# A change to a kernel

A Trainium2 kernel in raw Bass. Each change is traced through the code before it is run; then its result is given, and at the end why.

## The inputs

The reference program's inputs, by name, type and shape:

~~~text
x: float32 [625, 512]
src: int32 [20000]
dst: int32 [20000]
edge_type_2: int32 [20000]
L0_gnn_t0: float32 [1]
L0_gnn_mw1_0: float32 [512, 1024]
L0_gnn_mb1_0: float32 [1024]
L0_gnn_mlg_0: float32 [1024]
L0_gnn_mlb_0: float32 [1024]
L0_gnn_mw2_0: float32 [1024, 512]
L0_gnn_mb2_0: float32 [512]
L0_gnn_t1: float32 [1]
L0_gnn_mw1_1: float32 [512, 1024]
L0_gnn_mb1_1: float32 [1024]
L0_gnn_mlg_1: float32 [1024]
L0_gnn_mlb_1: float32 [1024]
L0_gnn_mw2_1: float32 [1024, 512]
L0_gnn_mb2_1: float32 [512]
L0_gnn_t2: float32 [1]
L0_gnn_mw1_2: float32 [512, 1024]
L0_gnn_mb1_2: float32 [1024]
L0_gnn_mlg_2: float32 [1024]
L0_gnn_mlb_2: float32 [1024]
L0_gnn_mw2_2: float32 [1024, 512]
L0_gnn_mb2_2: float32 [512]
L0_gnn_lng_1: float32 [512]
L0_gnn_lnb_1: float32 [512]
L0_gnn_lng_2: float32 [512]
L0_gnn_lnb_2: float32 [512]
L0_gnn_cw: float32 [1536, 512]
L0_gnn_cb: float32 [512]
L0_ffn_W_gate: float32 [512, 8]
L0_ffn_b_gate: float32 [8]
L0_ffn_W_thr: float32 [512, 1]
L0_ffn_b_thr: float32 [1]
L0_ffn_W_exp: float32 [8, 512, 512]
L0_ffn_b_exp: float32 [8, 512]
L1_gnn_Wq: float32 [2, 512, 512]
L1_gnn_bq: float32 [2, 512]
L1_gnn_Wk: float32 [2, 512, 512]
L1_gnn_Wv: float32 [2, 512, 512]
L1_gnn_Wo: float32 [2, 512, 512]
L1_gnn_bo: float32 [2, 512]
L1_gnn_W1: float32 [2, 64, 512]
L1_gnn_b1: float32 [2, 64]
L1_gnn_W2: float32 [2, 512, 64]
L1_gnn_b2: float32 [2, 512]
L1_gnn_g1: float32 [2, 512]
L1_gnn_beta1: float32 [2, 512]
L1_gnn_g2: float32 [2, 512]
L1_gnn_beta2: float32 [2, 512]
L1_gnn_ln_g: float32 [512]
L1_gnn_ln_b: float32 [512]
L1_ffn_gate_w: float32 [1, 512, 8]
L1_ffn_experts: float32 [8, 512, 512]
L2_gnn_basis1: float32 [30, 512, 512]
L2_gnn_att1: float32 [2, 30]
L2_gnn_gate_w1: float32 [2, 512, 1]
L2_gnn_root1: float32 [512, 512]
L2_gnn_bias1: float32 [512]
L2_gnn_basis2: float32 [30, 512, 512]
L2_gnn_att2: float32 [2, 30]
L2_gnn_gate_w2: float32 [2, 512, 1]
L2_gnn_root2: float32 [512, 512]
L2_gnn_bias2: float32 [512]
L2_ffn_router_w: float32 [512, 8]
L2_ffn_w1: float32 [8, 512, 64]
L2_ffn_b1: float32 [8, 64]
L2_ffn_w2: float32 [8, 64, 512]
L2_ffn_b2: float32 [8, 512]
L2_ffn_gamma: float32 [8, 512]
L2_ffn_beta: float32 [8, 512]
L3_gnn_W1: float32 [512, 512]
L3_gnn_b1: float32 [512]
L3_gnn_W2: float32 [512, 512]
L3_gnn_b2: float32 [512]
L3_ffn_gate_w: float32 [4, 512]
L3_ffn_thr_w: float32 [1, 512]
L3_ffn_fc1_w: float32 [4, 512, 512]
L3_ffn_lora_A: float32 [4, 512, 16]
L3_ffn_lora_B: float32 [4, 16, 512]
L3_ffn_fc2_w: float32 [4, 512, 512]
~~~

## The kernel

This version passes the check below. Parts that the changes do not touch are left out, as marked.

~~~python
from contextlib import ExitStack
import concourse.bass as bass
from concourse import mybir
from concourse.alu_op_type import AluOpType as ALU
ACT = mybir.ActivationFunctionType
AX = mybir.AxisListType
F32 = mybir.dt.float32
BF16 = mybir.dt.bfloat16
F32R = mybir.dt.float32r
FP16 = mybir.dt.float16
I32 = mybir.dt.int32
NODES = 625
P = 125
TILES = NODES // P
PADDED = 626
HALF = PADDED // 2
EDGES = 20000
CHUNKS = EDGES // P
D = 512
K = D // 128
# ... lines 21 to 27 left out
BIG = 1e30
class Semaphores:
    def __init__(self, nc, part):
        self.nc, self.part, self.known = nc, part, {}
# ... lines 32 to 35 left out
def accumulate(pe, out, pairs):
    for n, (lhsT, rhs) in enumerate(pairs):
        last = pe.matmul(out, lhsT, rhs, start=(n == 0), stop=(n == len(pairs) - 1))
    return last
def tile_of(columns, k, m):
    return columns[:, k, m * P:(m + 1) * P]
def halves(row):
    return row.rearrange("p (h n) -> p h n", h=2)
def spread(ap, n):
    return ap.unsqueeze(2).to_broadcast([ap.shape[0], ap.shape[1], n])
def count_edges(nc, b, t, load_next):
    S = Semaphores(nc, b.part)
    PS = b.psum
# ... lines 49 to 56 left out
    def sb(name, shape, dt=F32):
        return nc.alloc_sbuf_tensor(name, shape, dt)
# ... lines 59 to 72 left out
    pieces = []
# ... lines 74 to 280 left out
        last = pe.transpose(b.psum[:, bank, k * P:(k + 1) * P], b.XN[:, m, k * 128:(k + 1) * 128], b.ident[0:P, 0:P])
# ... lines 282 to 331 left out
def load_conv(sp, b, t, slot, done, layer, rows_free=None):
    W, V = b.W[slot], b.V[slot]
# ... lines 334 to 345 left out
def load_experts(sp, b, t, slot, done, weights, columns, rows, bias=None):
# ... lines 347 to 358 left out
def load_attention(sp, b, t, slot, done, layer):
    W, V = b.W[slot], b.V[slot]
# ... lines 361 to 404 left out
def conv(nc, b, t, layer, slot, loaded, loads, load_next):
    S = Semaphores(nc, b.part)
    PS = b.psum
    W, V = b.W[slot], b.V[slot]
# ... lines 409 to 432 left out
    own = [H2T[:, 2 + K, n * K:(n + 1) * K] for n in range(4)]
# ... lines 434 to 493 left out
    with nc.Block() as block:
# ... lines 495 to 505 left out
        def _(dve):
# ... lines 507 to 531 left out
            for c in range(K):
                bank = 4 * (c % 2)
# ... lines 534 to 546 left out
            for m in range(TILES):
                dve.wait_ge(S["up"], m + 1)
                bank = 2 * (m % 2)
# ... lines 550 to 557 left out
            for m in range(TILES):
# ... lines 559 to 561 left out
                else:
                    G = H1[:, m, 0:D]
# ... lines 564 to 585 left out
        def _(act):
# ... lines 587 to 593 left out
            def hidden_columns(m):
                act.wait_ge(S["mid_turned"], m + 1)
                for k in range(2 * K):
                    act.activation(H2T[:, k, m * P:(m + 1) * P], PS[:, 4 + k // 4, (k % 4) * P:(k % 4 + 1) * P], ACT.Relu,
                                   bias=cols["b"][:, k:k + 1], scale=cols["g"][:, k:k + 1]).then_inc(S["hidden"], 1)
# ... lines 599 to 617 left out
        def _(pe):
# ... lines 619 to 648 left out
            pe.wait_ge(loaded, loads)
# ... lines 650 to 709 left out
def threshold_gates_vector(dve, b, S, G, E, bias, cap):
# ... lines 711 to 719 left out
    dve.tensor_reduce(G["s"][:, :], lg[:, :, 0:E], AX.X, ALU.max).then_inc(S["gate"], 1)
    dve.wait_ge(S["gate"], 2)
    dve.tensor_tensor(lg[:, :, 0:E], lg[:, :, 0:E], spread(G["s"][:, :], E), ALU.subtract).then_inc(S["gate_shifted"], 1)
    dve.wait_ge(S["gate_exp"], 2)
    dve.tensor_reduce(G["s"][:, :], G["w"][:, :, :], AX.X, ALU.add).then_inc(S["gate"], 1)
    dve.tensor_scalar(G["t"][:, :], G["t"][:, :], 1.0, None, ALU.add).then_inc(S["gate"], 1)
    dve.wait_ge(S["gate"], 4)
    dve.reciprocal(G["s"][:, :], G["s"][:, :]).then_inc(S["gate"], 1)
    dve.reciprocal(G["t"][:, :], G["t"][:, :]).then_inc(S["gate"], 1)
    dve.wait_ge(S["gate"], 6)
    dve.tensor_tensor(G["w"][:, :, :], G["w"][:, :, :], spread(G["s"][:, :], E), ALU.mult).then_inc(S["gate"], 1)
    dve.tensor_scalar(G["t"][:, :], G["t"][:, :], cap, None, ALU.mult).then_inc(S["gate"], 1)
    dve.wait_ge(S["gate"], 8)
    dve.tensor_tensor(G["w"][:, :, :], G["w"][:, :, :], spread(G["t"][:, :], E), ALU.subtract).then_inc(S["gate"], 1)
    dve.wait_ge(S["gate"], 9)
    dve.tensor_scalar(G["w"][:, :, :], G["w"][:, :, :], 0.0, None, ALU.max).then_inc(S["gate"], 1)
    dve.wait_ge(S["gate"], 10)
    dve.tensor_reduce(G["s"][:, :], G["w"][:, :, :], AX.X, ALU.add).then_inc(S["gate"], 1)
    dve.wait_ge(S["gate"], 11)
    dve.scalar_tensor_tensor(G["t"][:, :], G["s"][:, :], 0.0, G["s"][:, :], ALU.is_equal, ALU.add).then_inc(S["gate"], 1)
    dve.wait_ge(S["gate"], 12)
    dve.reciprocal(G["t"][:, :], G["t"][:, :]).then_inc(S["gate"], 1)
    dve.wait_ge(S["gate"], 13)
    dve.tensor_tensor(G["w"][:, :, :], G["w"][:, :, :], spread(G["t"][:, :], E), ALU.mult).then_inc(S["gates"], 1)
def threshold_gates_scalar(act, b, S, G, E):
    act.wait_ge(S["gate_shifted"], 1)
    act.activation(G["w"][:, :, :], G["lg"][:, :, 0:E], ACT.Exp).then_inc(S["gate_exp"], 1)
    act.activation(G["t"][:, :], G["lg"][:, :, E], ACT.Exp, scale=-1.0).then_inc(S["gate_exp"], 1)
def logits_tensor(pe, b, S, weights, n):
    for m in range(TILES):
        last = accumulate(pe, b.psum[0:P, 7, m * n:(m + 1) * n],
                          [(tile_of(b.XT, k, m), weights[:, k, :]) for k in range(K)])
# ... lines 752 to 760 left out
def experts_vector(dve, b, S, w, first, end, E, parked=None):
    for n in range(first, end):
        e, m = divmod(n, TILES)
        if parked is not None and n < len(parked):
            dve.wait_ge(S["parked"], n + 1)
            product = parked[n]
        else:
            dve.wait_ge(S["expert"], n + 1)
            product = b.psum[0:P, n % EXPERT_BANKS, :]
        if n >= TILES:
            dve.wait_ge(S["expert_out"], n - TILES + 1)
        dve.scalar_tensor_tensor(b.X[:, m, :], product, w[:, m, e:e + 1], b.X[:, m, :],
                                 ALU.mult, ALU.add).then_inc(S["expert_out"], 1)
        if e == E - 1:
            dve.wait_ge(S["expert_out"], n + 1)
# ... lines 776 to 798 stand in the diff
        if e >= 2:
            act.wait_ge(S[used], steps * (e - 1))
        act.activation(self.w[0][:, e % 2, :], W[:, (e % 4) * K * D:(e % 4 + 1) * K * D], ACT.Copy).then_inc(S["w_high"], 1)
    def split_w_low(self, pool, S, W, e):
        pool.wait_ge(S["w_high"], e + 1)
# ... lines 804 to 810 stand in the diff
                                    for k in range(K) for px, pw in ((0, 0), (0, 1), (1, 0))])
def experts_tensor(pe, b, S, W, first, end, E, parked=0, parts=None):
    for n in range(first, end):
        e, m = divmod(n, TILES)
        if parts is None and e >= 4 and m == 0:
            pe.wait_ge(S[f"ring_in{e % 4}"], 16)
        before = n - EXPERT_BANKS
# ... lines 818 to 821 left out
        if parts is not None:
            parts.product(pe, b, S, b.psum[:, n % EXPERT_BANKS, :], e, m).then_inc(S["expert"], 1)
# ... lines 824 to 833 left out
def experts_sync(sp, b, S, t, weights, W, E, split=False):
    for e in range(4, E):
        if split:
            sp.wait_ge(S["w_low"], e - 3)
        else:
# ... lines 839 to 845 stand in the diff
    gate = b.U[slot][:, 0:K * (E + 1)].rearrange("p (k e) -> p k e", k=K)
    G = gate_buffers(b, E)
# ... lines 848 to 856 stand in the diff
        def _(pool):
            for e in range(E):
                parts.split_w_low(pool, S, W, e)
        @block.vector
        def _(dve):
            parts.split_x_low(dve, b, S)
            dve.wait_ge(loaded, loads)
            threshold_gates_vector(dve, b, S, G, E, V[0:P, 0:E + 1], 0.25)
            dve.wait_ge(S["gates"], 1)
            experts_vector(dve, b, S, G["w"], 0, TILES, E)
            dve.wait_ge(S["gates_turned"], 1)
            dve.tensor_copy(wT[:, 0:4 * P], b.psum[0:E, 5, 0:4 * P]).then_inc(S["gates_out"], 1)
            dve.tensor_copy(wT[:, 4 * P:], b.psum[0:E, 6, 0:P]).then_inc(S["gates_out"], 1)
            experts_vector(dve, b, S, G["w"], TILES, 2 * TILES, E)
            dve.wait_ge(S["expert_out"], 2 * TILES)
            for m in range(TILES):
# ... lines 873 to 879 stand in the diff
            act.wait_ge(loaded, loads)
            parts.split_w_high(act, S, W, 0)
# ... lines 882 to 887 stand in the diff
            pe.wait_ge(loaded, loads)
            logits_tensor(pe, b, S, gate, E + 1)
            experts_tensor(pe, b, S, W, 0, TILES, E, parts=parts)
            pe.wait_ge(S["gates"], 1)
            for m in range(TILES):
                last = pe.transpose(b.psum[0:E, 5 + m // 4, (m % 4) * P:(m % 4 + 1) * P], G["w"][:, m, :],
# ... lines 894 to 897 left out
            for m in range(TILES):
                if m >= 2:
                    pe.wait_ge(S["bias_out"], m - 1)
                pe.matmul(b.psum[0:P, 5 + m % 2, :], wT[:, m * P:(m + 1) * P], bias, start=True, stop=True
                          ).then_inc(S["bias"], 1)
            experts_tensor(pe, b, S, W, 2 * TILES, E * TILES, E, parts=parts)
def ffn_sinkhorn(nc, b, t, slot, loaded, loads, load_next):
    S = Semaphores(nc, b.part)
    E, ROUNDS = 8, 8
    TOP = NODES // E
    PICKS = -(-TOP // 8)
    SENTINELS = 8 * PICKS - TOP
    W = b.W[slot]
    PS = b.psum
# ... lines 912 to 917 left out
    WIDTH = NODES + SENTINELS
# ... lines 919 to 927 left out
    parts = Halves(b)
    with nc.Block() as block:
# ... lines 930 to 938 left out
        def _(dve):
# ... lines 940 to 943 left out
            for i in range(ROUNDS):
# ... lines 945 to 950 left out
                dve.tensor_reduce(rr[:, :], T2[:, :, :], AX.X, ALU.add).then_inc(S["bal"], 1)
# ... lines 952 to 966 left out
            dve.tensor_scalar(picked[:, :], rank[PICKS % 2][:, 0:NODES], -1.0, None, ALU.is_equal).then_inc(S["picked"], 1)
# ... lines 968 to 971 left out
            dve.tensor_reduce(rr[:, :], sel[:, :, :], AX.X, ALU.add).then_inc(S["comb"], 1)
            dve.scalar_tensor_tensor(w[:, :, :], T[:, :, :], 0.5, sel[:, :, :], ALU.is_gt, ALU.mult).then_inc(S["comb"], 1)
# ... lines 974 to 982 left out
        def _(act):
            parts.split_x_high(act, b, S)
            act.wait_ge(loaded, loads)
            for e in range(2):
                parts.split_w_high(act, S, W, e)
            for n in range(PARKED):
                act.wait_ge(S["expert"], n + 1)
                act.activation(parked[n], PS[0:P, n % EXPERT_BANKS, :], ACT.Copy).then_inc(S["parked"], 1)
# ... lines 991 to 996 left out
        def _(pe):
            pe.wait_ge(loaded, loads)
# ... lines 999 to 1014 left out
def attention(nc, b, t, layer, slot, loaded, loads, load_next, C, edged):
    S = Semaphores(nc, b.part)
    PS = b.psum
    HEADS, DH = 8, 64
    W, V = b.W[slot], b.V[slot]
    wq, wk, wv, wo = (W[:, n * K * D:(n + 1) * K * D].rearrange("p (k n) -> p k n", k=K) for n in range(4))
    w1 = V[:, 0:256].rearrange("p (k n) -> p k n", k=K)
    w2 = V[0:64, 256:768]
    ln_g, ln_b = V[0:P, 1024:1536], V[0:P, 1536:2048]
    cols = column_vectors(b, slot, [(n, K) for n in ("bq", "bo", "b2", "g1", "beta1", "g2", "beta2")] + [("b1", 1)])
# ... lines 1025 to 1034 stand in the diff
    top = b.sb("score_max", [P, ITEMS, 2])
    ntop = b.sb("minus_max", [P, ITEMS, 2])
# ... lines 1037 to 1047 stand in the diff
                bank = 2 * (c % 4)
                dve.wait_ge(S[product], c + 1)
                dve.scalar_tensor_tensor(halves(z[:, c, :]), PS[:, bank:bank + 2, 0:HALF], bias[:, c:c + 1],
                                         halves(b.XT[:, c, :]), ALU.add, ALU.add).then_inc(S[tag + "_sums"], 1)
            if c >= 1:
                dve.wait_ge(S[tag + "_sums"], c)
                dve.bn_stats(bs[:, c - 1, 0, :], z[:, c - 1, 0:HALF]).then_inc(S[tag + "_stats"], 1)
                dve.bn_stats(bs[:, c - 1, 1, :], z[:, c - 1, HALF:NODES]).then_inc(S[tag + "_stats"], 1)
# ... lines 1056 to 1067 left out
        dve.tensor_tensor(bv[:, 3, :], shift, bv[:, 3, :], ALU.subtract).then_inc(S[tag], 1)
# ... lines 1069 to 1072 left out
    def batch_norm_scalar(act, tag):
# ... lines 1074 to 1076 left out
        for c in range(1, K, 2):
            act.activation(b.XT[:, c, 0:NODES], z[:, c, 0:NODES], ACT.Identity, bias=bv[:, 3, c:c + 1],
                           scale=bv[:, 2, c:c + 1]).then_inc(S[tag + "_odd"], 1)
    with nc.Block() as block:
        @block.sync
        def _(sp):
# ... lines 1083 to 1088 stand in the diff
                    pool.tensor_scalar(ring[n % RING][:, e, :], ring[n % RING][:, e, :], inv[:, n, e:e + 1],
                                       edged[:, n // PAIRS:n // PAIRS + 1], ALU.mult, ALU.mult).then_inc(S["scaled"], 1)
            if layer == 1:
                for m in range(TILES):
                    pool.tensor_tensor(b.X[:, m, :], b.X[:, m, :], ln_b, ALU.add).then_inc(S["last_shift"], 1)
                pool.wait_ge(S["last_shift"], TILES)
                for m in range(TILES):
                    pool.wait_ge(S["last_norm"], m + 1)
# ... lines 1097 to 1137 stand in the diff
                    dve.wait_ge(S["scores"], n + 1)
                    if n >= RING:
                        dve.wait_ge(S["turned"], n - RING + 1)
                    for e in range(2):
                        dve.tensor_tensor_reduce(halves(ring[n % RING][:, e, :]), PS[0:P, 2 * e:2 * e + 2, 0:HALF],
                                                 halves(C[:, m, :]), 1.0, -3e38, ALU.add, ALU.max, top[:, n, e:e + 1]
# ... lines 1144 to 1153 left out
            if layer == 1:
                for step in range(TILES + 4):
# ... lines 1156 to 1163 left out
                    if 2 <= step <= TILES + 1:
                        m = step - 2
                        dve.wait_ge(S["last_gain"], m + 1)
                        dve.tensor_tensor(b.X[:, m, :], b.X[:, m, :], b.XN[:, m, :], ALU.add).then_inc(S["last_sum"], 1)
# ... lines 1168 to 1172 left out
        def _(act):
            def source_tiles(n):
                act.wait_ge(S["turned"], n + 1)
                if n >= 2:
                    act.wait_ge(S["pv"], n - 1)
                act.activation(pT[:, n % 2, :, 0:4, :].rearrange("p e s d -> p e (s d)"), PS[0:P, 4:6, 0:4 * P], ACT.Copy
                               ).then_inc(S["turned_first"], 1)
            def attended(m):
# ... lines 1181 to 1196 stand in the diff
                if n < ITEMS:
                    act.wait_ge(S["ntop"], n + 1)
                    for e in range(2):
                        act.activation(ring[n % RING][:, e, :], ring[n % RING][:, e, :], ACT.Exp,
                                       bias=ntop[:, n, e:e + 1], scale=1.0, accum_out=total[:, n, e:e + 1]
# ... lines 1202 to 1207 left out
            act.activation(halves(fT), PS[0:64, 0:2, 0:HALF], ACT.Relu, bias=cols["b1"][0:64, :]).then_inc(S["ff"], 1)
            batch_norm_scalar(act, "bn2")
            if layer == 1:
                for step in range(TILES + 4):
                    if step < TILES:
                        tile_root(act, b, S, "last", step)
                    if 1 <= step <= TILES:
                        m = step - 1
                        act.wait_ge(S["last_nmr"], m + 1)
                        act.activation(b.XN[:, m, :], PS[0:P, m, :], ACT.Identity, bias=b.nmr[:, m:m + 1],
                                       scale=b.rstd[:, m:m + 1]).then_inc(S["last_norm"], 1)
                    if 2 <= step <= TILES + 1:
                        tile_root(act, b, S, "pre", step - 2)
                    if step >= 4:
                        input_column(act, b, S, step - 4, 5 + (step - 4) % 3)
# ... lines 1223 to 1241 stand in the diff
                if n >= 1:
                    pe.wait_ge(S["scored"], 2 * n)
                for half in range(2):
                    for e in range(2):
                        rows = slice(DH * e, DH * e + DH)
                        last = pe.matmul(PS[0:P, 2 * e + half, 0:HALF], qT[rows, pair, m * P:(m + 1) * P],
                                         kT[rows, pair, half * HALF:(half + 1) * HALF], start=True, stop=True)
                last.then_inc(S["scores"], 1)
            def turn(n):
# ... lines 1251 to 1254 left out
                for e in range(2):
                    for s in range(TILES):
                        bank, at = (4 + e, s * P) if s < 4 else (6, e * P)
# ... lines 1258 to 1281 left out
            pe.wait_ge(S["padding"], 1)
# ... lines 1283 to 1311 left out
def relations(nc, b, t, layer, slot, loaded, loads, load_next, C2):
    S = Semaphores(nc, b.part)
    PS = b.psum
# ... lines 1315 to 1317 left out
    bias = b.V[slot][0:P, 0:D]
# ... lines 1319 to 1326 left out
    with nc.Block() as block:
# ... lines 1328 to 1335 left out
        def _(dve):
# ... lines 1337 to 1341 left out
            for m in range(TILES):
                dve.tensor_scalar(xg[:, 1, m, :], b.XN[:, m, :], g[:, m, 1:2], None, ALU.mult).then_inc(S["gated_1"], 1)
            for n in range(UNITS):
                dve.wait_ge(S["gathered"], n + 1)
                out, bank = gathered(n, 0)
                dve.tensor_copy(out, PS[0:64, bank, 0:HALF]).then_inc(S["y_low"], 1)
            dve.wait_ge(loaded, loads)
            for m in range(TILES):
                dve.wait_ge(S["sum"], m + 1)
                if layer == 0:
                    dve.tensor_tensor(xg[:, 0, m, :], PS[0:P, m, :], bias, ALU.add).then_inc(S["biased"], 1)
                else:
                    dve.tensor_tensor(xg[:, 0, m, :], PS[0:P, m, :], bias, ALU.add).then_inc(S["biased"], 1)
                    dve.wait_ge(S["biased"], m + 1)
                    dve.tensor_tensor(b.X[:, m, :], xg[:, 0, m, :], b.X[:, m, :], ALU.add).then_inc(S["added"], 1)
# ... lines 1357 to 1359 left out
        def _(act):
# ... lines 1361 to 1364 left out
            for m in range(TILES):
                act.activation(xg[:, 0, m, :], b.XN[:, m, :], ACT.Copy, scale=g[:, m, 0:1]).then_inc(S["gated_0"], 1)
            for n in range(UNITS):
                act.wait_ge(S["gathered"], n + 1)
                out, bank = gathered(n, 1)
                act.activation(out, PS[64:128, bank, 0:HALF], ACT.Copy).then_inc(S["y_high"], 1)
            if layer == 0:
                for m in range(TILES):
                    act.wait_ge(S["biased"], m + 1)
                    act.activation(b.XN[:, m, :], xg[:, 0, m, :], ACT.Relu).then_inc(S["x_rows"], 1)
                for m in range(TILES):
                    act.wait_ge(S["x_turned"], m + 1)
                    act.activation(b.XT[:, :, m * P:(m + 1) * P], PS[:, m, 0:K * P].rearrange("p (k n) -> p k n", k=K),
                                   ACT.Copy).then_inc(S["x_columns"], 1)
# ... lines 1379 to 1420 left out
def ffn_top2(nc, b, t, slot, loaded, loads, load_next):
    S = Semaphores(nc, b.part)
    PS = b.psum
    E = 8
# ... lines 1425 to 1440 left out
    fT = b.sb("hidden_columns", [128, K, PADDED])
# ... lines 1442 to 1455 left out
        slot = 2 + n % 2 if n < 2 * TILES else n % 4
        return 2 * slot, n - 1 if n < 2 * TILES + 2 else n - 3 if n >= 2 * TILES + 4 else 0
    with nc.Block() as block:
# ... lines 1459 to 1494 left out
        def _(dve):
# ... lines 1496 to 1534 left out
            for q in range(PAIRS):
                o = q % 2
                for m in range(TILES):
                    n = q * TILES + m
                    bank, _ = banks(n)
# ... lines 1540 to 1595 left out
        def _(act):
            def hidden_columns(c):
                act.wait_ge(S["hidden"], c + 1)
                bank = 2 * (c % 2)
# ... lines 1600 to 1607 left out
            for q in range(PAIRS):
# ... lines 1609 to 1611 left out
                for m in range(TILES):
                    for j in range(2):
                        act.activation(y[:, q % 2, m, j, :], y[:, q % 2, m, j, :], ACT.Identity,
                                       bias=nm[:, q % 2, m, j:j + 1], scale=ws[:, q % 2, m, j:j + 1]
# ... lines 1616 to 1618 left out
        def _(pe):
# ... lines 1620 to 1629 left out
            def expert_pair(q):
                pe.wait_ge(S["hidden_out"], q + 1)
                for m in range(TILES):
                    n = q * TILES + m
                    bank, left = banks(n)
# ... lines 1635 to 1671 left out
def isomorphism(nc, b, t, slot, loaded, loads, load_next):
    S = Semaphores(nc, b.part)
    PS = b.psum
# ... lines 1675 to 1680 left out
    fT = b.sb("hidden_columns", [128, K, PADDED])
    with nc.Block() as block:
# ... lines 1683 to 1686 left out
        def _(dve):
            dve.wait_ge(loaded, loads)
            for m in range(TILES):
                dve.tensor_tensor(b.X[:, m, :], b.X[:, m, :], b2, ALU.add).then_inc(S["b2"], 1)
# ... lines 1691 to 1695 left out
            for m in range(TILES):
                dve.wait_ge(S["down"], m + 1)
                dve.tensor_tensor(b.X[:, m, :], PS[0:P, m, :], b.X[:, m, :], ALU.add).then_inc(S["added"], 1)
# ... lines 1699 to 1701 left out
        def _(act):
            act.wait_ge(loaded, loads)
# ... lines 1704 to 1709 left out
        def _(pe):
# ... lines 1711 to 1717 left out
            pe.wait_ge(loaded, loads)
# ... lines 1719 to 1725 left out
            for m in range(TILES):
                accumulate(pe, PS[0:P, m, :], [(tile_of(fT, k, m), w2[:, k, :]) for k in range(K)]).then_inc(S["down"], 1)
# ... lines 1728 to 1732 left out
def ffn_lora(nc, b, t, slot, loaded, loads, out):
    S = Semaphores(nc, b.part)
    PS = b.psum
    E, R = 4, 16
# ... lines 1737 to 1741 left out
    G = gate_buffers(b, E)
    ROWS = E * R
    parts = Halves(b)
    EVEN_HALF = parts.x[0].shape[2] // 2
# ... lines 1746 to 1757 left out
    with nc.Block() as block:
        @block.sync
        def _(sp):
# ... lines 1761 to 1763 left out
            for m in range(TILES):
                sp.wait_ge(S["added"], m + 1)
                sp.dma_start(out[m * P:(m + 1) * P, :], b.X[:, m, :]).then_inc(S["stored"], 16)
            sp.wait_ge(S["stored"], 16 * TILES)
        @block.gpsimd
        def _(pool):
# ... lines 1770 to 1775 left out
            pool.wait_ge(loaded, loads)
# ... lines 1777 to 1784 left out
        def _(dve):
# ... lines 1786 to 1791 left out
            dve.tensor_copy(halves(wide_w), PS[:, 4:6, 0:EVEN_HALF]).then_inc(S["wide_out"], 1)
# ... lines 1793 to 1795 left out
            dve.wait_ge(S["low"], CHUNKS_H // 2)
# ... lines 1797 to 1805 left out
        def _(act):
            parts.split_x_high(act, b, S)
            act.wait_ge(loaded, loads)
# ... lines 1809 to 1811 left out
            for n in range(CHUNKS_H):
                act.wait_ge(S["hidden"], n + 1)
                if n >= K:
                    act.wait_ge(S["low"], (n - K) // 2 + 1)
                bank = 2 * (n % 2)
                act.activation(halves(hT[:, n % K, :]), PS[:, bank:bank + 2, 0:EVEN_HALF], ACT.Relu
                               ).then_inc(S["hidden_out"], 1)
                if n % K == K - 1 and n // K + 2 < E:
                    parts.split_w_high(act, S, W, n // K + 2, "hidden", K)
        @block.tensor
        def _(pe):
            pe.wait_ge(loaded, loads)
            logits_tensor(pe, b, S, gate, E + 1)
            def hidden(n):
# ... lines 1826 to 1832 stand in the diff
                    last = accumulate(pe, PS[:, 2 * (n % 2) + h, 0:EVEN_HALF],
                                      [(parts.w[pw][:, e % 2, k * D + c * 128:k * D + (c + 1) * 128],
                                        parts.x[px][:, k, h * EVEN_HALF:(h + 1) * EVEN_HALF])
                                       for k in range(K) for px, pw in ((0, 0), (0, 1), (1, 0))])
                last.then_inc(S["hidden"], 1)
            def low(pair):
# ... lines 1839 to 1845 left out
                last.then_inc(S["low"], 1)
# ... lines 1847 to 1878 left out
            for m in range(TILES):
                pe.wait_ge(S["low_columns"], 1 if (m + 1) * P <= EVEN_HALF else 2)
                pe.matmul(PS[0:P, PRODUCT_BANKS[m], :], lT[:, m * P:(m + 1) * P], up_fc2[:, :], start=True, stop=True
                          ).then_inc(S["product"], 1)
class Buffers:
    def __init__(self, nc):
        self.nc, self.part = nc, "all"
        sb = self.sb
        self.ident = sb("ident", [128, 128])
        self.ones = sb("ones", [128, 128])
        self.X = sb("X", [P, TILES, D])
        self.XN = sb("XN", [P, TILES, D])
        self.XT = sb("XT", [128, K, PADDED])
        self.CT = sb("CT", [P, TILES, PADDED])
        self.W = [sb(f"W{n}", [128, 4 * K * D]) for n in range(2)]
        self.V = [sb(f"V{n}", [128, 8 * D]) for n in range(2)]
        self.U = [sb(f"U{n}", [128, 48]) for n in range(2)]
        self.stats = sb("stats", [P, TILES, 2, 6])
        self.mv = sb("mv", [P, TILES, 2])
        self.var = sb("var", [P, TILES])
        self.root = sb("root", [P, TILES])
        self.rstd = sb("rstd", [P, TILES])
        self.nmr = sb("nmr", [P, TILES])
        self.temperatures = sb("temperatures", [128, 3])
        self.extremes = sb("extremes", [P, TILES, 2])
        self.psum = nc.alloc_psum_tensor("PS", [128, 8, BANK], F32)
        self.mixed_dram = nc.dram_tensor("mixed_dram", [2, 128, STEPS * D], F32).ap()
        self.counts_dram = nc.dram_tensor("counts_dram", [3, P, TILES * PADDED], F32).ap()
    def sb(self, name, shape):
        return self.nc.alloc_sbuf_tensor(f"{self.part}_{name}", shape, F32)
def build(nc, t, out, parts=None, tap=None):
# ... lines 1910 to 1920 left out
    loaded = [nc.alloc_semaphore(f"loaded_{n}") for n in range(len(loaders))]
    b.counts_loaded = nc.alloc_semaphore("counts_loaded")
# ... lines 1923 to 1926 left out
    def own(n):
        return n % 2, loaded[n], 16 * LOADS[n], lambda sp: load_part(n + 1, sp)
    def run(part, *args):
        if tap and len(tap_state) and tap_state[0] >= tap:
            return
        with nc.cleanup_on_exit():
            b.part = f"part{tap_state[0]}"
            part(nc, b, t, *args)
        tap_state[0] += 1
    tap_state = [0]
    def load_first(sp, rows_free):
        assert load_conv(sp, b, t, 0, loaded[0], 0, rows_free) == LOADS[0]
    run(count_edges, load_first)
# ... lines 1940 to 1950 stand in the diff
    with nc.sbuf_tensor("relation_counts", [P, 2, TILES, PADDED], F32) as C2:
        for n in range(2):
            run(relations, n, *own(7 + n), C2)
    run(ffn_top2, *own(9))
    run(isomorphism, *own(10))
    slot, done, loads, _ = own(11)
    run(ffn_lora, slot, done, loads, out)
# ... lines 1958 to 2014 left out
~~~

## The check

Each version is built for the chip and then run in the instruction-level simulator with its race detector on. The run must end, and the outputs must be finite and agree with the reference within bounds. A version can fail by a data race, a semaphore race, a deadlock, NaN or inf, wrong values, a read of memory that it has not written, or a refusal by the build. The simulator fills memory that was never written with NaN and refuses most reads of bytes that still belong to an earlier tile. The race detector takes semaphore waits and drains, with what follows from them, as order. Queue order serves between TensorE's matmuls and transposes, except in the row-tile case below; on another engine it does not order a compute instruction's write after an earlier compute instruction's read, whatever the distance. It also counts as data races, when nothing orders them, two engines on one PSUM bank and 32-partition quadrant, reads included; two matmuls from different row tiles of one tiling mode into one bank and quadrant; and two Pool instructions in which different Q7 cores both read or both write the same 16 partitions, the cores being counted from each operand's start partition. A wait on an engine's compute instruction covers its earlier compute instructions. Most reads of SBUF or PSUM bytes last written under another tensor's name are refused, padding included.

## Change 1, to the kernel above

~~~diff
--- before.py
+++ after.py
@@ -776,23 +776,25 @@
             input_rows(dve, b, S, m)
 class Halves:
     TILE = 128
-    def __init__(self, b):
+    WIDTH = (TILES - 1) * P + TILE
+    def __init__(self, b, x=None, w=None):
         def sb(name, shape):
             return b.nc.alloc_sbuf_tensor(f"{b.part}_{name}", shape, F32R)
-        width = (TILES - 1) * P + self.TILE
-        self.x = [sb(f"x_{n}", [128, K, width]) for n in ("high", "low")]
-        self.w = [sb(f"w_{n}", [128, 2, K * D]) for n in ("high", "low")]
+        self.x = x or [sb(f"x_{n}", [128, K, self.WIDTH]) for n in ("high", "low")]
+        self.w = w or [sb(f"w_{n}", [128, 2, K * D]) for n in ("high", "low")]
     def x_tile(self, part, k, m):
         return self.x[part][:, k, m * P:m * P + self.TILE]
     def split_x_high(self, act, b, S):
-        act.activation(self.x[0][:, :, 0:NODES], b.XT[:, :, 0:NODES], ACT.Copy).then_inc(S["x_high"], 1)
+        for k in range(K):
+            act.activation(self.x[0][:, k, 0:NODES], b.XT[:, k, 0:NODES], ACT.Copy).then_inc(S["x_high"], 1)
     def split_x_low(self, dve, b, S):
         for x in self.x:
             dve.tensor_scalar(x[:, :, NODES:], b.XT[:, :, 0:x.shape[2] - NODES], 0.0, None, ALU.mult
                               ).then_inc(S["x_padding"], 1)
-        dve.wait_ge(S["x_high"], 1)
-        dve.tensor_tensor(self.x[1][:, :, 0:NODES], b.XT[:, :, 0:NODES], self.x[0][:, :, 0:NODES].bitcast(F32),
-                          ALU.subtract).then_inc(S["x_low"], 1)
+        for k in range(K):
+            dve.wait_ge(S["x_high"], k + 1)
+            dve.tensor_tensor(self.x[1][:, k, 0:NODES], b.XT[:, k, 0:NODES], self.x[0][:, k, 0:NODES].bitcast(F32),
+                              ALU.subtract).then_inc(S["x_low"], 1)
     def split_w_high(self, act, S, W, e, used="expert", steps=TILES):
         if e >= 4:
             act.wait_ge(S[f"ring_in{e % 4}"], 16)
@@ -804,7 +806,7 @@
         pool.tensor_tensor(self.w[1][:, e % 2, :], W[:, (e % 4) * K * D:(e % 4 + 1) * K * D],
                            self.w[0][:, e % 2, :].bitcast(F32), ALU.subtract).then_inc(S["w_low"], 1)
     def product(self, pe, b, S, out, e, m):
-        pe.wait_ge(S["x_low"], 1)
+        pe.wait_ge(S["x_low"], K)
         pe.wait_ge(S["x_padding"], 2)
         pe.wait_ge(S["w_low"], e + 1)
         return accumulate(pe, out, [(self.x_tile(px, k, m), self.w[pw][:, e % 2, k * D:(k + 1) * D])
@@ -839,7 +841,7 @@
             sp.wait_ge(S["expert"], TILES * (e - 3))
         sp.dma_start(W[:, (e - 4) * K * D:(e - 3) * K * D].rearrange("p (k n) -> p k n", k=K),
                      t[weights][e].rearrange("(k p) n -> p k n", p=128)).then_inc(S[f"ring_in{e % 4}"], 16)
-def ffn_threshold(nc, b, t, slot, loaded, loads, load_next):
+def ffn_threshold(nc, b, t, slot, loaded, loads, load_next, C, edged):
     S = Semaphores(nc, b.part)
     E = 8
     W, V = b.W[slot], b.V[slot]
@@ -848,9 +850,27 @@
     wT = b.sb("gates_columns", [E, NODES])
     bias = V[0:E, D:2 * D]
     parts = Halves(b)
+    pieces = [(C[:, :, 0:D], b.XN[:, :, :]),
+              (C[:, :, D:], V[0:P, 4 * D:4 * D + TILES * (PADDED - D)].rearrange("p (m n) -> p m n", m=TILES))]
+    def edges_vector(dve):
+        dve.wait_ge(b.counts_loaded, 16)
+        dve.tensor_reduce(edged[:, :], C[:, :, :], AX.X, ALU.max).then_inc(S["edged"], 1)
+        for counts, none in pieces:
+            dve.tensor_scalar(none, counts, 0.0, None, ALU.is_equal).then_inc(S["none"], 1)
+        dve.wait_ge(S["edged"], 1)
+        dve.tensor_scalar(edged[:, :], edged[:, :], 0.0, None, ALU.is_gt).then_inc(S["edged"], 1)
+        dve.wait_ge(S["none"], 2)
+        for counts, none in pieces:
+            dve.tensor_tensor(counts, counts, none, ALU.add).then_inc(S["counts_safe"], 1)
+    def logarithms_vector(dve):
+        dve.wait_ge(S["counts_log"], 1)
+        for counts, none in pieces:
+            dve.scalar_tensor_tensor(counts, none, -BIG, counts, ALU.mult, ALU.add).then_inc(S["log_counts"], 1)
+        dve.wait_ge(S["log_counts"], 2)
     with nc.Block() as block:
         @block.sync
         def _(sp):
+            sp.dma_start(C[:, :, :].rearrange("p m n -> p (m n)"), b.counts_dram[0]).then_inc(b.counts_loaded, 16)
             experts_sync(sp, b, S, t, "L0_ffn_W_exp", W, E, split=True)
             load_next(sp)
         @block.gpsimd
@@ -873,7 +893,11 @@
                 dve.wait_ge(S["bias"], m + 1)
                 dve.tensor_tensor(b.X[:, m, :], b.psum[0:P, 5 + m % 2, :], b.X[:, m, :], ALU.add).then_inc(S["bias_out"], 1)
             dve.wait_ge(S["bias_out"], TILES)
-            experts_vector(dve, b, S, G["w"], 2 * TILES, E * TILES, E)
+            experts_vector(dve, b, S, G["w"], 2 * TILES, 3 * TILES, E)
+            edges_vector(dve)
+            experts_vector(dve, b, S, G["w"], 3 * TILES, 4 * TILES, E)
+            logarithms_vector(dve)
+            experts_vector(dve, b, S, G["w"], 4 * TILES, E * TILES, E)
         @block.scalar
         def _(act):
             parts.split_x_high(act, b, S)
@@ -882,6 +906,9 @@
             threshold_gates_scalar(act, b, S, G, E)
             for e in range(1, E):
                 parts.split_w_high(act, S, W, e)
+                if e == 4:
+                    act.wait_ge(S["counts_safe"], 2)
+                    act.activation(C[:, :, :], C[:, :, :], ACT.Ln).then_inc(S["counts_log"], 1)
             input_columns(act, b, S, expert_turn_bank, 2)
         @block.tensor
         def _(pe):
@@ -1025,10 +1052,21 @@
     PAIRS = HEADS // 2
     ITEMS = TILES * PAIRS
     RING = 3
-    qT = b.sb("q_columns", [128, K, PADDED])
-    kT = b.sb("k_columns", [128, K, PADDED])
+    qT = b.sb("q_columns", [128, K, Halves.WIDTH])
+    kT = b.sb("k_columns", [128, K, Halves.WIDTH])
+    bqs = b.sb("bq_scaled", [128, K])
+    STEPS_IN = [("q", 0), ("k", 0), ("q", 1), ("k", 1), ("v", 0), ("v", 1)]
+    HALF_D = D // 2
+    EVEN_HALF = Halves.WIDTH // 2
+    with nc.sbuf_tensor(f"{b.part}_x_high", [128, K, Halves.WIDTH], F32R) as x_high, \
+            nc.sbuf_tensor(f"{b.part}_x_low", [128, K, Halves.WIDTH], F32R) as x_low, \
+            nc.sbuf_tensor(f"{b.part}_w_high", [128, 2, K, HALF_D], F32R) as w_high, \
+            nc.sbuf_tensor(f"{b.part}_w_low", [128, 2, K, HALF_D], F32R) as w_low:
+        parts = Halves(b, [x_high, x_low], [w_high, w_low])
+    def raw_step(s):
+        matrix, half = STEPS_IN[s]
+        return {"q": wq, "k": wk, "v": wv}[matrix][:, :, half * HALF_D:(half + 1) * HALF_D]
     v = b.XN
-    bqs = b.sb("bq_scaled", [128, K])
     ring = [b.sb(f"scores{n}", [P, 2, PADDED]) for n in range(RING - 1)]
     ring.append(V[0:P, 4 * D:4 * D + 2 * PADDED].rearrange("p (a n) -> p a n", a=2))
     pT = b.sb("probabilities_turned", [P, 2, 2, TILES, P])
@@ -1037,11 +1075,11 @@
     total = b.sb("prob_sum", [P, ITEMS, 2])
     inv = b.sb("inverse_sum", [P, ITEMS, 2])
     aT = b.sb("attended_columns", [128, K, PADDED])
-    fT = kT[0:64, 0, :]
+    fT = kT[0:64, 0, 0:PADDED]
     bs = b.sb("batch_stats", [128, K, 2, 6])
     bm = b.sb("batch_mean", [128, K, 2])
     bv = b.sb("batch_scale", [128, 4, K])
-    z = qT
+    z = qT[:, :, 0:PADDED]
     def batch_norm_vector(dve, tag, product, bias, gain, shift):
         for c in range(K + 1):
             if c < K:
@@ -1083,6 +1121,10 @@
             load_next(sp)
         @block.gpsimd
         def _(pool):
+            for s in range(len(STEPS_IN)):
+                pool.wait_ge(S["w_high"], s + 1)
+                pool.tensor_tensor(w_low[:, s % 2, :, :], raw_step(s), w_high[:, s % 2, :, :].bitcast(F32), ALU.subtract
+                                   ).then_inc(S["w_low"], 1)
             for n in range(ITEMS):
                 pool.wait_ge(S["inv"], n + 1)
                 for e in range(2):
@@ -1097,41 +1139,22 @@
                     pool.tensor_tensor(b.XN[:, m, :], b.XN[:, m, :], ln_g, ALU.mult).then_inc(S["last_gain"], 1)
         @block.vector
         def _(dve):
+            parts.split_x_low(dve, b, S)
             def last_source_tile(n):
                 dve.wait_ge(S["turned"], n + 1)
                 if n >= 2:
                     dve.wait_ge(S["pv"], n - 1)
                 dve.tensor_copy(pT[:, n % 2, :, 4, :], PS[0:P, 6, 0:2 * P].rearrange("p (e d) -> p e d", e=2)).then_inc(S["turned_last"], 1)
-            if layer == 0:
-                dve.wait_ge(b.counts_loaded, 16)
-                dve.tensor_reduce(edged[:, :], C[:, :, :], AX.X, ALU.max).then_inc(S["edged"], 1)
-                dve.wait_ge(S["edged"], 1)
-                dve.tensor_scalar(edged[:, :], edged[:, :], 0.0, None, ALU.is_gt).then_inc(S["edged"], 1)
-                dve.tensor_scalar(v[:, :, :], C[:, :, 0:D], 0.0, None, ALU.is_equal).then_inc(S["none"], 1)
-                dve.tensor_scalar(aT[0:P, 0:1, 0:TILES * (PADDED - D)].rearrange("p a (m n) -> p (a m) n", m=TILES),
-                                  C[:, :, D:], 0.0, None, ALU.is_equal).then_inc(S["none"], 1)
-                dve.wait_ge(S["none"], 2)
-                dve.tensor_tensor(C[:, :, 0:D], C[:, :, 0:D], v[:, :, :], ALU.add).then_inc(S["none"], 1)
-                dve.tensor_tensor(C[:, :, D:], C[:, :, D:],
-                                  aT[0:P, 0:1, 0:TILES * (PADDED - D)].rearrange("p a (m n) -> p (a m) n", m=TILES),
-                                  ALU.add).then_inc(S["counts_safe"], 1)
-                dve.wait_ge(S["counts_log"], 1)
-                dve.scalar_tensor_tensor(C[:, :, 0:D], v[:, :, :], -BIG, C[:, :, 0:D], ALU.mult, ALU.add
-                                         ).then_inc(S["log_counts"], 1)
-                dve.scalar_tensor_tensor(C[:, :, D:],
-                                         aT[0:P, 0:1, 0:TILES * (PADDED - D)].rearrange("p a (m n) -> p (a m) n", m=TILES),
-                                         -BIG, C[:, :, D:], ALU.mult, ALU.add).then_inc(S["log_counts"], 1)
-                dve.wait_ge(S["log_counts"], 2)
-            dve.memset(aT[:, :, NODES:], 0.0).then_inc(S["padding"], 1)
             dve.wait_ge(loaded, loads)
             dve.tensor_scalar(bqs[:, :], cols["bq"], float(DH) ** -0.5, None, ALU.mult).then_inc(S["bq"], 1)
             for c in range(K):
-                dve.wait_ge(S["qk"], 2 * c + 2)
+                dve.wait_ge(S["k"], c + 1)
                 bank = 4 * (c % 2) + 2
-                dve.tensor_copy(halves(kT[:, c, :]), PS[:, bank:bank + 2, 0:HALF]).then_inc(S["k_out"], 1)
+                dve.tensor_copy(halves(kT[:, c, :]), PS[:, bank:bank + 2, 0:EVEN_HALF]).then_inc(S["k_out"], 1)
             for m in range(TILES):
                 dve.wait_ge(S["v"], m + 1)
                 dve.tensor_copy(v[:, m, :], PS[0:P, m, :]).then_inc(S["v_out"], 1)
+            dve.memset(aT[:, :, NODES:], 0.0).then_inc(S["padding"], 1)
             for n in range(ITEMS + 2):
                 if n < ITEMS:
                     m, pair = divmod(n, PAIRS)
@@ -1181,16 +1204,24 @@
                 act.wait_ge(S["pv"], PAIRS * (m + 1))
                 act.activation(aT[:, :, m * P:(m + 1) * P], PS[:, 7, 0:K * P].rearrange("p (k n) -> p k n", k=K),
                                ACT.Copy).then_inc(S["att_columns"], 1)
-            if layer == 0:
-                act.wait_ge(S["counts_safe"], 1)
-                act.wait_ge(S["none"], 3)
-                act.activation(C[:, :, :], C[:, :, :], ACT.Ln).then_inc(S["counts_log"], 1)
+            def split_high(s):
+                if s >= 2:
+                    matrix, half = STEPS_IN[s - 2]
+                    act.wait_ge(S[matrix], 2 * (half + 1))
+                act.activation(w_high[:, s % 2, :, :], raw_step(s), ACT.Copy).then_inc(S["w_high"], 1)
+            act.wait_ge(loaded, loads)
+            split_high(0)
+            parts.split_x_high(act, b, S)
+            split_high(1)
             act.wait_ge(S["bq"], 1)
             for c in range(K):
-                act.wait_ge(S["qk"], 2 * c + 1)
+                act.wait_ge(S["q"], c + 1)
                 bank = 4 * (c % 2)
-                act.activation(halves(qT[:, c, :]), PS[:, bank:bank + 2, 0:HALF], ACT.Identity, bias=bqs[:, c:c + 1],
+                act.activation(halves(qT[:, c, :]), PS[:, bank:bank + 2, 0:EVEN_HALF], ACT.Identity, bias=bqs[:, c:c + 1],
                                scale=float(DH) ** -0.5).then_inc(S["q_out"], 1)
+                if c % 2 == 1:
+                    split_high(c + 1)
+                    split_high(c + 2)
             for n in range(ITEMS + 2):
                 if n >= 4 and (n - 4) % PAIRS == PAIRS - 1:
                     attended((n - 4) // PAIRS)
@@ -1223,19 +1254,39 @@
         @block.tensor
         def _(pe):
             pe.wait_ge(loaded, loads)
-            for c in range(K):
-                for part, w in enumerate((wq, wk)):
-                    if c >= 2:
-                        pe.wait_ge(S[("q_out", "k_out")[part]], c - 1)
-                    for h in range(2):
-                        last = accumulate(pe, PS[:, 4 * (c % 2) + 2 * part + h, 0:HALF],
-                                          [(w[:, k, c * 128:(c + 1) * 128], b.XT[:, k, h * HALF:(h + 1) * HALF])
-                                           for k in range(K)])
-                    last.then_inc(S["qk"], 1)
-            pe.wait_ge(S["q_out"], K)
-            pe.wait_ge(S["k_out"], K)
-            for m in range(TILES):
-                accumulate(pe, PS[0:P, m, :], [(tile_of(b.XT, k, m), wv[:, k, :]) for k in range(K)]).then_inc(S["v"], 1)
+            pe.wait_ge(S["x_padding"], 2)
+            PASSES = ((0, 0), (1, 0), (0, 1))
+            for s, (matrix, half) in enumerate(STEPS_IN):
+                pe.wait_ge(S["w_high"], s + 1)
+                if s > 0:
+                    pe.wait_ge(S["w_low"], s + 1)
+                w = [part[:, s % 2, :, :] for part in parts.w]
+                if matrix != "v":
+                    side = "qk".index(matrix)
+                    for c in (2 * half, 2 * half + 1):
+                        if c >= 2:
+                            pe.wait_ge(S[("q_out", "k_out")[side]], c - 1)
+                        for n, (px, pw) in enumerate(PASSES):
+                            if s == 0 and c == 0 and n == 2:
+                                pe.wait_ge(S["w_low"], 1)
+                            for k in range(K):
+                                if s == 0 and c == 0 and n < 2:
+                                    pe.wait_ge(S[("x_high", "x_low")[n]], k + 1)
+                                for h in range(2):
+                                    last = pe.matmul(PS[:, 4 * (c % 2) + 2 * side + h, 0:EVEN_HALF],
+                                                     w[pw][:, k, (c % 2) * 128:(c % 2 + 1) * 128],
+                                                     parts.x[px][:, k, h * EVEN_HALF:(h + 1) * EVEN_HALF],
+                                                     start=(n == 0 and k == 0), stop=(n == 2 and k == K - 1))
+                        last.then_inc(S[matrix], 1)
+                    continue
+                if half == 0:
+                    pe.wait_ge(S["q_out"], K)
+                    pe.wait_ge(S["k_out"], K)
+                for m in range(TILES):
+                    last = accumulate(pe, PS[:, m, half * HALF_D:(half + 1) * HALF_D],
+                                      [(parts.x_tile(px, k, m), w[pw][:, k, :]) for k in range(K) for px, pw in PASSES])
+                    if half == 1:
+                        last.then_inc(S["v"], 1)
             pe.wait_ge(S["v_out"], TILES)
             def scores(n):
                 m, pair = divmod(n, PAIRS)
@@ -1826,7 +1877,7 @@
                 e, c = divmod(n, K)
                 if n >= 2:
                     pe.wait_ge(S["hidden_out"], n - 1)
-                pe.wait_ge(S["x_low"], 1)
+                pe.wait_ge(S["x_low"], K)
                 pe.wait_ge(S["x_padding"], 2)
                 pe.wait_ge(S["w_low"], e + 1)
                 for h in range(2):
@@ -1940,11 +1991,7 @@
     for n in range(3):
         run(conv, n, *own(n))
     with nc.sbuf_tensor("log_counts", [P, TILES, PADDED], F32) as C, nc.sbuf_tensor("edged", [P, TILES], F32) as edged:
-        slot, done, loads, load_next = own(3)
-        def load_counts(sp, load_next=load_next):
-            sp.dma_start(C[:, :, :].rearrange("p m n -> p (m n)"), b.counts_dram[0]).then_inc(b.counts_loaded, 16)
-            load_next(sp)
-        run(ffn_threshold, slot, done, loads, load_counts)
+        run(ffn_threshold, *own(3), C, edged)
         for n in range(2):
             run(attention, n, *own(4 + n), C, edged)
     run(ffn_sinkhorn, *own(6))
~~~

### Trace

**Step 1, hunks in order.**
- `Halves`: `WIDTH` = 4*125+128 = 628; optional `x`, `w`. `split_x_high` and `split_x_low` now run per k, so `x_high` and `x_low` each count to 4. `product` waits `x_low` K.
- `ffn_threshold`: takes C, edged. Scratch `pieces` in `b.XN` and V columns 2048..2617. DVE gets `edges_vector` and `logarithms_vector`, ACT an Ln after e == 4, SP the counts load first. Semaphores edged, none, counts_safe, counts_log, log_counts.
- `attention` buffers: qT, kT widened to 628, bqs moved up, four F32R tensors in a `with` that ends at once, later buffers placed after it, `fT` and `z` sliced.
- Pool: six `w_low` subtractions. DVE: `split_x_low`, counts work removed, aT memset moved below the v copies. ACT: `split_high`. PE: split projections in banks 0-7, semaphores q, k, v.
- `ffn_lora`: `x_low` wait K. `build`: the counts load wrapper removed.

**Step 2, per-k split.** The increment count is K for both semaphores. `product` waits `S["x_low"], K`, and lora's `hidden` waits K. `dve.wait_ge(S["x_high"], k + 1)` precedes each read of slice k. Any unseen wait on x_low in sinkhorn is not printed; its printed route is `product`.

**Step 3, threshold counts, data order.** C is loaded by SP, and DVE waits `counts_loaded` 16. The reduce and the two is_equal ops read C. The in-place add to C is a write after those reads on one engine, so queue order is not enough. `dve.wait_ge(S["none"], 2)` comes after the reduce in issue and covers it. `edged` in place follows a wait on edged 1. The adds bring counts_safe to 2; ACT waits 2, runs Ln over [125,5,626], increments counts_log. DVE waits 1, then writes counts from `none` and C. Shapes: C[:, :, 512:626] is [125,5,114], and 5*114 = 570 columns fit V. A zero count gives 1, ln 0, then -1e30: as before.

**Step 4, is the scratch free?** Does anything live in XN during this part? Products read parts.x; X is the running sum. XN is rewritten by `input_rows` only at e == 7. That write follows DVE's reads of `none`, and `dve.wait_ge(S["log_counts"], 2)` orders it. V's printed uses are columns 0..8 and 512..1023; the tail is written by DVE before being read. DVE has waited `loaded` before that, so the load cannot land on it later. C and edged reach the attention parts in a later block.

**Step 5, could ACT's wait at e == 4 lock?** `split_w_high(4)` needs expert >= 15 and ring_in0. Then ACT waits counts_safe 2. DVE reaches it after experts 0..14, which need w for e = 0, 1, 2 only. Experts 15..19 need w_low 4, produced from w_high 4, which ACT issued at e == 3. DVE then waits counts_log, which ACT can give. `split_w_high(5)` needs expert >= 20: PE has w for e = 3, and banks are released by expert_out from DVE's range 10..14, which runs before `edges_vector`. No cycle.

**Step 6, attention space.** The new peak is q, k and the four temporaries. Sizes rounded up to 32 bytes:
- Buffers: 1024 + 20480 + 10016 + 12544 + 65536 + 32768 + 384 + 256 + 64 + 128 + 32 + 64 = 143296.
- C 12544, edged 32: 155872. qT, kT 20096, bqs 32: 176000.
- x two of 10048 = 20096; w two of 8192 = 16384: 212480.

The Trainium skill, on SBUF, gives 224 KiB less 16 KiB, about 208 KiB. A few hundred bytes remain. Later buffers (two rings 10048, pT 10016, aT 10016, small ones about 930) total about 31 KB, below 36480. Any allocation in unprinted `build` lines could upset this; none is shown. Column vectors are 29 columns out of U's 48, apparently a view.

**Step 7, aliasing.** x_high and the others share bytes with ring, pT, aT and the statistics. Which new-name write comes first? bqs is allocated before the `with`, so it does not overlap. The first is the aT memset, after DVE waited `S["v"], m + 1` up to 5. PE gives v 5 after its last read of x and w. PE itself waited x_low 4, x_padding 2, w_high 6, w_low 6, so DVE's own reads of x_high, Pool's reads of w_high and all writes are done. ring waits `scores`, which PE issues after v_out. pT waits `turned`, later still. Reads under new names follow writes under new names: ring and pT regions are filled first, and aT padding comes from the memset. This holds for Pool too, since its ring writes wait `inv`.

**Step 8, weight slots.** s = 0, 1: no wait. s = 2 waits q >= 2, s = 3 k >= 2, s = 4 q >= 4, s = 5 k >= 4. Each is exactly the end of step s-2 on PE. Does Pool finish reading w_high slot 0 before ACT rewrites it at s = 2? PE waits w_low 1 at c == 0, n == 2, before q 1 is given; so q 2 implies it. Pool rewrites w_low slot 0 after w_high 3, hence after q 2. Pool reads raw W after ACT, which waited `loaded`.

**Step 9, PE first, middle, last.** Step 0, c 0: pass 0 reads x_high[k] after x_high k+1 and x_padding 2; pass 1 reads x_low[k] after x_low k+1; pass 2 reads w_low after 1. Banks 0,1, with start once per bank. c 1: banks 4,5. Step 1: banks 2,3 then 6,7. Step 2, c 2 waits q_out 1 before banks 0,1; c 3 waits q_out 2. Step 3 does the same with k_out. Step 4 waits both at 4, then writes banks 0..4, columns 0..255. Step 5 writes columns 256..511 of those banks with a new start. By the skill's PSUM page start clears bits, not data; the first half is complete, so it survives. DVE reads bank m after v m+1. Widths 314 and 256 fit a bank.

**Step 10, deadlock in attention.** ACT emits w_high 1, four x_high, w_high 2 without depending on PE; DVE finishes x_low, then bq. ACT c = 1 needs q 2, then k 2, which PE gives without q_out. c = 2 needs w_high 3, issued. c = 3 then split 4 and 5; k 4 needs k_out 2 from DVE and w_high 4, issued. Step 4 needs w_high 5. All advance.

**Step 11, removed waits and views.** The old edged, none and log_counts waits in attention go with their work. qT halves at 314 write flat column h*314+n, so scores' HALF slices of kT read columns 0..625, all written; column 625 comes from zero padding. `z` and `fT` keep 626 columns, so `halves` splits evenly. PE still waits padding 1, given after v without needing later PE work.

**Step 12, weighing.** No fault is found. The riskiest access is the aT memset over the temporaries' bytes, closed by `dve.wait_ge(S["v"], m + 1)`. Remaining doubts are the margin of a few hundred bytes and use of tensors after their `with` ends. The forecast is that the version passes.

Verdict before the run: it passes the check (chance of passing: 86 in 100).

### Result

The version passed the check.

## Why change 1 passed

A near version failed with a data race:

~~~text
RaceCondition: Single-core race (core 0)
WRITE(part5_bq_scaled) without proper synchronization with prior op READ(part5_x_high) which is PE instruction #3411, but this WRITE is only synchronized with PE instructions through #3337.
Prior Instruction I-6385 :  PE Matmult out=[dt.float32@PS_set+3072:[[4096, 128], [1, 314]]] in=[dt.float32r@part5_x_high_set:[[2512, 128], [1, 314]], dt.float32r@part5_w_low_set+1152:[[2048, 128], [1, 128]]] start_tensor_calc=False stop_tensor_calc=False tile_size=(128, 128) tile_position=(0, 0) 
[cut]
~~~

From that version to this one (the hunks that bear on the fault; 12 others are left out):

~~~diff
--- before.py
+++ after.py
@@ -1028,4 +1055,5 @@
     qT = b.sb("q_columns", [128, K, Halves.WIDTH])
     kT = b.sb("k_columns", [128, K, Halves.WIDTH])
+    bqs = b.sb("bq_scaled", [128, K])
     STEPS_IN = [("q", 0), ("k", 0), ("q", 1), ("k", 1), ("v", 0), ("v", 1)]
     HALF_D = D // 2
@@ -1040,8 +1068,6 @@
         return {"q": wq, "k": wk, "v": wv}[matrix][:, :, half * HALF_D:(half + 1) * HALF_D]
     v = b.XN
-    bqs = b.sb("bq_scaled", [128, K])
     ring = [b.sb(f"scores{n}", [P, 2, PADDED]) for n in range(RING - 1)]
     ring.append(V[0:P, 4 * D:4 * D + 2 * PADDED].rearrange("p (a n) -> p a n", a=2))
-    none_last = V[0:P, 4 * D:4 * D + TILES * (PADDED - D)].rearrange("p (m n) -> p m n", m=TILES)
     pT = b.sb("probabilities_turned", [P, 2, 2, TILES, P])
     top = b.sb("score_max", [P, ITEMS, 2])
~~~

The weak place is `bqs`. Four temporaries in attention are freed as their `with` ends, yet PE reads them until the v products are done. Any buffer allocated afterwards may get their bytes, so its first write must follow those reads.

`bqs` is written early, right after `dve.wait_ge(loaded, loads)`, with no wait on a product. This version has `bqs = b.sb("bq_scaled", [128, K])` above the `with`, so it has its own bytes. The near version had it below, after `v = b.XN`. Its run reports the write of `part5_bq_scaled` against PE's read of `part5_x_high`. The offsets PS 3072 (bank 6) and `w_low` 1152 (slot 1, k 0, second 128 columns) fit a k projection at an odd c. DVE had fed x_low to PE, but nothing led back from that matmul to DVE.

The remaining late buffers start after `dve.wait_ge(S["v"], m + 1)` has reached 5; the first write is `dve.memset(aT[:, :, NODES:], 0.0)`. The deciding rule is the detector's: waits give order. The sharing of bytes is shown by the message.

On a chip. No chip run of this version is shown, and a pass in the simulator leaves that open.

The trace in hindsight. Step 7 decided it: "bqs is allocated before the `with`, so it does not overlap", then the v waits for the later buffers. Recounted: 143296 + 12576 + 20096 + 32 + 36480 = 212480, which leaves a few hundred bytes of about 208 KiB; slot waits of 2, 2, 4, 4 for s = 2 to 5; expert waits of 15 and 20. Step 12 names the aT memset as riskiest; the near run broke at bqs, which step 7 had closed. Step 2 leaned on unprinted sinkhorn lines, and step 6 on unprinted `build` allocations. The pass settles both, along with the margin of a few hundred bytes and the use of tensors after their `with` ends, as far as the check goes.

To carry over. When temporaries are used after their allocation scope has ended, list each buffer allocated afterwards and check that its first write waits for the last reader of the temporaries on every engine; a buffer written early, such as a scaled bias, must have its own bytes, as when it is allocated before them.
